# A change to a kernel

A Trainium2 kernel in raw Bass for eight cores. Each change is traced through the code before it is run; then its result is given, and at the end why.

## The inputs

From the reference program:

~~~python
kernel_name = 'mk_recurrent_d1_jaxref_1024_19e06c'
def setup_inputs(seed: int = 0):
    np.random.seed(seed)
    _w = jnp.asarray
    def _L0_attn_setup():
        import jax, jax.numpy as jnp
        import numpy as np
        EMBED_DIM = 1024
        NUM_HEADS = 16
        CONTEXT = 250
        MAX_PERIOD = 10000.0
        HEAD_DIM = EMBED_DIM // NUM_HEADS
        def _apply_rope(q, k):
            B, H, T, D = q.shape
            ds = jnp.arange(D // 2, dtype=jnp.float32)
            freqs = jnp.exp(ds * (-np.log(MAX_PERIOD) * 2.0 / D))
            ts = jnp.arange(T, dtype=jnp.float32)
            ang = ts[:, None] * freqs[None, :]
            cos = jnp.cos(ang)
            sin = jnp.sin(ang)
            def rot(x):
                xr = x.reshape(B, H, T, D // 2, 2)
                xa, xb = (xr[..., 0], xr[..., 1])
                ya = xa * cos - xb * sin
                yb = xa * sin + xb * cos
                return jnp.stack([ya, yb], axis=-1).reshape(B, H, T, D)
            return (rot(q), rot(k))
        key = jax.random.key(seed)
        k1, k2, k3 = jax.random.split(key, 3)
        B, T = (2, 2048)
        query = jax.random.normal(k1, (B, T, EMBED_DIM), jnp.float32)
        in_proj_w = jax.random.normal(k2, (3 * EMBED_DIM, EMBED_DIM), jnp.float32) * EMBED_DIM ** (-0.5)
        out_proj_w = jax.random.normal(k3, (EMBED_DIM, EMBED_DIM), jnp.float32) * EMBED_DIM ** (-0.5)
        return {'query': query, 'in_proj_w': in_proj_w, 'out_proj_w': out_proj_w}
    _L0_attn_in = _L0_attn_setup()
    def _L0_ffn_setup():
        import jax, jax.numpy as jnp
        import numpy as np
        import math
        D_IN = 1024
        FEATURES = (4096, 4096, 1024)
        BATCH, SEQ = (8, 2048)
        def _conn_dense(kernel_bool, x):
            w = jnp.where(kernel_bool, jnp.float32(1.0), jnp.float32(-1.0))
            return x @ w
        key = jax.random.key(seed)
        kx, kk0, kk1, kk2 = jax.random.split(key, 4)
        x = jax.random.normal(kx, (BATCH, SEQ, D_IN), dtype=jnp.float32)
        k0 = jax.random.randint(kk0, (2 * D_IN, FEATURES[0]), 0, 2).astype(jnp.bool_)
        k1 = jax.random.randint(kk1, (FEATURES[0], FEATURES[1]), 0, 2).astype(jnp.bool_)
        k2 = jax.random.randint(kk2, (FEATURES[1], FEATURES[2]), 0, 2).astype(jnp.bool_)
        s0 = jnp.asarray(1.0 / math.sqrt(2 * D_IN), dtype=jnp.float32)
        s1 = jnp.asarray(1.0 / math.sqrt(FEATURES[0]), dtype=jnp.float32)
        s2 = jnp.asarray(1.0 / math.sqrt(FEATURES[1]), dtype=jnp.float32)
        return {'x': x, 'k0': k0, 'k1': k1, 'k2': k2, 's0': s0, 's1': s1, 's2': s2}
    _L0_ffn_in = _L0_ffn_setup()
    _d = {
        "L0_attn_query": _L0_attn_in["query"],
        "L0_attn_in_proj_w": _L0_attn_in["in_proj_w"],
        "L0_attn_out_proj_w": _L0_attn_in["out_proj_w"],
        "L0_ffn_k0": _L0_ffn_in["k0"],
        "L0_ffn_k1": _L0_ffn_in["k1"],
        "L0_ffn_k2": _L0_ffn_in["k2"],
        "L0_ffn_s0": _L0_ffn_in["s0"],
        "L0_ffn_s1": _L0_ffn_in["s1"],
        "L0_ffn_s2": _L0_ffn_in["s2"],
    }
    _x0 = _d["L0_attn_query"]
    _d["L0_attn_query"] = jax.random.normal(jax.random.fold_in(jax.random.key(seed), 1), (8, 2048, 1024), dtype=_x0.dtype)
    del _x0
    return _d
~~~

## The kernel

This version passes the check below. Parts that the changes do not touch are left out, as marked.

~~~python
import numpy as np
import ml_dtypes
import concourse.bass as bass
import concourse.mybir as mybir
from concourse.bass_utils import run_bass_kernel_spmd
F32 = mybir.dt.float32
F16 = mybir.dt.float16
BF16 = mybir.dt.bfloat16
F8 = mybir.dt.float8e4
U8 = mybir.dt.uint8
U16 = mybir.dt.uint16
U32 = mybir.dt.uint32
# ... lines 13 to 16 left out
NB = 4
# ... lines 18 to 31 left out
F0_FROM = 2
F0_ROUNDS = ["q k 1 6 7 2 5 v 4 3".split()] + ["1 6 q 7 2 5 k 4 v 3".split()] * 7
# ... lines 34 to 40 stand in the diff
LN_SLOT = [4, 17, 30, 43]
WP_ORDER = [("qk", 0), ("qk", 1), ("qk", 2), ("qk", 3), ("v", 0), ("v", 1), ("qk", 4), ("qk", 5), ("qk", 6),
            ("v", 2), ("v", 3), ("qk", 7)]
# ... lines 44 to 51 left out
def build_nc():
# ... lines 53 to 58 left out
    dk2 = nc.dram_tensor("k2", [4, 2, 128, 4096], U8, kind="ExternalInput")
# ... lines 60 to 65 left out
    dw0 = nc.dram_tensor("w0s", [8, 128, 4096], U8, kind="Internal")
    dw0t = nc.dram_tensor("w0t", [8, 128, 4096], U8, kind="Internal")
# ... lines 68 to 77 left out
    ringA = sbuf("ringA", [128, 8 * 4096], U8)
    ringF = [ringA[:, i * 4096:(i + 1) * 4096] for i in range(8)]
    ringP = [sbuf(f"ringP{i}", [128, 4096], U8) for i in range(4)]
# ... lines 81 to 104 left out
    first = [at(f"first{i}", [128, 4096], U8, h2, i * 8192 + 4096) for i in range(4)]
# ... lines 106 to 117 left out
    ps = [nc.alloc_psum_tensor(f"ps{i}", [128, 512], F32) for i in range(8)]
    def sem(name):
        return nc.alloc_semaphore(name)
# ... lines 121 to 129 left out
    s_pst = [sem(f"dma_P_store{i}") for i in range(4)]
    s_dst = [sem(f"dma_D_store{i}") for i in range(4)]
# ... lines 132 to 135 left out
    s_w2 = sem("dma_w2_store")
# ... lines 137 to 139 left out
    s_ob = [sem(f"dma_ob{i}") for i in range(4)]
    s_out = [sem(f"dma_out{i}") for i in range(4)]
# ... lines 142 to 149 stand in the diff
    d_s20 = sem("dve_f0_s2")
    d_s30 = sem("dve_f0_s3")
    d_c220 = sem("dve_f0_c22")
# ... lines 153 to 159 stand in the diff
    p_f0 = sem("pe_f0")
    p_w = sem("pe_product")
    p_qk = sem("pe_qk")
    p_v = sem("pe_v")
# ... lines 164 to 229 left out
    def ft_unit(t):
        G, u = divmod(t, 14)
# ... lines 232 to 234 left out
    def av_bank(b, c):
        if b == 0:
            return 7
        G, u = divmod(6 * c + 9, 14)
        return ft_bank(G, 1 if 4 <= u < 10 else 6, 1)
    def m0_no(b, g):
# ... lines 241 to 248 stand in the diff
        return (4 if b else 3) + 2 * j + hh
# ... lines 250 to 263 left out
    for (qi, i), slot in K2_SLOT.items():
        ring_add(("k2", qi, i), slot)
# ... lines 266 to 280 left out
    for n, key in enumerate(ring_seq):
# ... lines 282 to 285 left out
    def ring_tile(key):
        return ringF[ring[key][0]]
# ... lines 288 to 302 left out
    q_count, p_stores, p_seen = {}, [0] * 4, {}
# ... lines 304 to 346 left out
    def ring_key_free(key):
        kind = key[0]
        if kind == "a":
            g = key[1]
            return [(p_f0, 4 * g + 4), (s_dst[g % 4], 16 * (g // 4 + 1))]
# ... lines 352 to 362 left out
        if kind == "k2":
# ... lines 364 to 370 left out
            return [(p_w, f2_done(0, 1, 3))]
# ... lines 372 to 378 stand in the diff
        return [(p_w, f2_done(key[1], 1, key[2]))]
    with nc.Block() as block:
        @block.sync
        def _(e):
# ... lines 383 to 389 left out
            def load_seq(n):
                key = ring_seq[n]
                if key[0] == "d":
                    if key[1] == 1:
                        e.wait_ge(s_dst[key[2] % 4], 16 * 2)
# ... lines 395 to 401 stand in the diff
                    if m in RAW:
                        load(key, dk1.ap()[g, RAW[m]])
                    else:
                        load(key, dw1.ap()[g, TSUM[m]])
                else:
                    _k, b, m, i = key
                    if m in RAW:
                        load(key, dk2.ap()[RAW[m], i])
                    else:
                        load(key, dw2.ap()[TSUM[m], i])
            def load_r(g, qi):
                load(("r", g, qi), dk1.ap()[g, qi])
            def prob_transpose(b, s):
                c, h = divmod(s, 2)
# ... lines 416 to 420 left out
            def h2_transpose(b, t):
                G, m, c = ft_unit(t)
                if b >= F0_FROM and G == 0:
# ... lines 424 to 437 left out
            def load_q(b, kind, j):
                t = WO_TILE[j] if kind == "wo" else wp_tile(kind, j)
                if kind == "qk":
                    if j >= 2:
                        e.wait_ge(p_qk, 16 * b + 2 * (j - 2) + 2)
                    else:
                        e.wait_ge(p_op, 8 * b - (0 if j else 2))
                elif kind == "v":
                    if j >= 2:
# ... lines 447 to 454 stand in the diff
                    e.wait_ge(p_qk, 16 * b + 16)
                else:
                    e.wait_ge(p_v, 8 * b + 8)
                if b == 1 or b == 2 and kind != "wo":
                    e.wait_ge(s_pst[t], 16 * p_seen[(b, kind, j)])
# ... lines 460 to 478 stand in the diff
                cols = slice(b * 512, (b + 1) * 512)
# ... lines 480 to 485 left out
            for g in range(8):
                if g >= 5:
                    e.wait_ge(p_f0, [12, 15, 19][g - 5])
# ... lines 489 to 499 left out
            for b in range(NB):
                base = base_of.get(b, 0)
                fbase = base + (16 if b >= F0_FROM else 8)
                if b >= F0_FROM:
                    for r in range(8):
                        if r < 6:
                            load_q(b, "qk", r + 2)
                        load_seq(base + 8 + 2 * r)
                        load_seq(base + 9 + 2 * r)
                        if r == 3:
                            load_q(b, "v", 2)
                            load_q(b, "v", 3)
                    for j in range(4):
                        load_q(b, "wo", j)
# ... lines 514 to 529 stand in the diff
                        if t >= 2:
                            h2_transpose(b, t - 2)
# ... lines 532 to 542 stand in the diff
                        elif pos == 5 and g + 2 < 8:
                            load_r(g + 2, 1)
# ... lines 545 to 553 left out
                    if b == 0:
                        for i in k2_at.get(t, []):
                            load(("k2",) + k2_seq[i], dk2.ap()[k2_seq[i][0], k2_seq[i][1]])
                if b + 1 < NB:
                    load_tables(b + 1)
                if b == 0:
                    for n in range(8):
                        load_seq(n)
# ... lines 562 to 566 left out
                    e.wait_ge(s_w2, 16 * 4)
# ... lines 568 to 578 left out
            for n in range(8):
                tt, fh = out_tile(NB - 1, n)
# ... lines 581 to 587 left out
        def _(e):
# ... lines 589 to 600 left out
            def store_p(b, n):
# ... lines 602 to 604 left out
                e.dma_start(dwb.ap()[wp_row(kind, j)], ringP[t][:].bitcast(BF16)).then_inc(s_pst[t], 16)
            def store_t(g, which):
                if which == 0:
                    e.wait_ge(v_t1, g + 1)
                    e.dma_start(dw1.ap()[g, 0], ring_tile(("r", g, 1))[:]).then_inc(s_t1[g % 2], 16)
# ... lines 610 to 613 left out
                    e.wait_ge(v_t3, g + 1)
                    e.dma_start(dw1.ap()[g, 2], x3_tile(g)[:]).then_inc(s_t3[g % 2], 16)
# ... lines 616 to 621 stand in the diff
                e.dma_start(xb[:], dx.ap()[t * 128:(t + 1) * 128, :]).then_inc(s_x, 16)
            def load_wo(j):
# ... lines 624 to 635 left out
                e.dma_start(ringP[t][:].bitcast(BF16), dwp.ap()[wp_row("wo", j)]).then_inc(s_P[t], 16)
            def store_w2(w, i):
                if w == 0:
                    e.wait_ge(v_t1w, i + 1)
                    src, s = quad(h1, "s3"), s_w2
                elif w == 1:
                    e.wait_ge(a_t2w, i + 1)
                    src, s = quad(h1, "s4"), s_w2
                elif w == 2:
                    e.wait_ge(v_t3w, i + 1)
                    e.dma_start(dw2.ap()[2, i], ring_tile(("k2", 1, i))[:]).then_inc(s_w2a, 16)
                    return
                else:
                    e.wait_ge(a_t4w, i + 1)
                    e.dma_start(dw2.ap()[3, i], ring_tile(("k2", 2, i))[:]).then_inc(s_w2b, 16)
                    return
                e.dma_start(dw2.ap()[w, i], src[:, i * 2048:(i + 1) * 2048].bitcast(U8)).then_inc(s, 16)
            def load_ob(b, n):
                tt, fh = out_tile(b, n)
# ... lines 655 to 665 left out
            def store_out(b, n):
                tt, fh = out_tile(b, n)
# ... lines 668 to 672 left out
            def keep(g):
                e.wait_ge(v_d0, g + 1)
                e.dma_start(dw0.ap()[g], ring_tile(("a", g))[:]).then_inc(s_dst[g % 4], 16)
# ... lines 676 to 712 left out
            for j in range(4):
                t = WO_TILE[j]
                e.wait_ge(s_P[t], 16)
                e.dma_start(dwb.ap()[wp_row("wo", j)], ringP[t][:].bitcast(BF16)).then_inc(s_pst[t], 16)
# ... lines 717 to 729 left out
            for b in range(1, NB):
                if b == 1:
                    load_stage(1, 2)
                    load_stage(1, 3)
                    for n in range(KEPT0):
# ... lines 735 to 747 stand in the diff
                    if b + 1 < NB:
# ... lines 749 to 752 left out
        def _(e):
# ... lines 754 to 768 left out
            def f0_unit(b, g, u):
# ... lines 770 to 782 left out
                for kc in range(8):
                    col = (u * 8 + kc) * 128
                    ins = e.matmul(ps[bk][:], w[:, col:col + 128], xn[:, kc * 512:kc * 512 + 512],
                                   start=kc == 0, stop=kc == 7)
                ins.then_inc(p_f0, 1)
                bank_free[bk] = (a_f0, 32 * b + k + 1)
            def f0_product(b, g, m):
# ... lines 790 to 796 left out
                if g == 0 and m == 6:
                    e.wait_ge(v_xs, 4 * (b - F0_FROM) + 4)
# ... lines 799 to 802 left out
                dt, tt = [ring_tile((k, b, g))[:].bitcast(F8) for k in "dt"]
                for fc in range(2):
                    for kc in range(4):
                        if m in F0_RAW:
                            kh, k2 = F0_RAW[m]
# ... lines 808 to 814 stand in the diff
                            o = (k2 * 4 + kc) * 512 + th * 256
                            a = xn[:, o:o + 256]
                        else:
                            a = xs[m][:, kc * 256:kc * 256 + 256]
                        ins = e.matmul(ps[bk][:, fc * 256:fc * 256 + 256], w, a,
                                       start=fresh and fc == 0 and kc == 0, stop=fc == 1 and kc == 3,
# ... lines 821 to 824 left out
            def wait_p(b, kind, j):
                n = WP_ORDER.index((kind, j)) if kind != "wo" else 0
                if kind == "wo" and b == 0:
                    e.wait_ge(s_P[WO_TILE[j]], 16)
                elif kind != "wo" and (b == 0 or b == 1 and n < KEPT0):
                    e.wait_ge(a_cast, cast_no(b, n))
                else:
                    t = WO_TILE[j] if kind == "wo" else wp_tile(kind, j)
                    e.wait_ge(s_Q[t], 16 * q_count[(b, kind, j)])
            def qk_unit(b, g, isk):
                bk = 3 + isk
                wait_bank(bk)
                wait_p(b, "qk", g)
                w = ringP[wp_tile("qk", g)][:].bitcast(BF16)
                for kc in range(8):
                    col = (isk * 8 + kc) * 128
                    ins = e.matmul(ps[bk][:], w[:, col:col + 128], xn[:, kc * 512:kc * 512 + 512],
                                   start=kc == 0, stop=kc == 7)
                ins.then_inc(p_qk, 1)
                bank_free[bk] = (v_rope, 16 * b + 2 * g + isk + 1)
            def v_unit(b, g):
                half, tt = divmod(g, 4)
# ... lines 847 to 854 left out
                ins.then_inc(p_v, 1)
# ... lines 856 to 892 left out
            def unit(b, t):
# ... lines 894 to 906 left out
                if G == 0 and c == 0:
                    if m == 1:
                        e.wait_ge(a_f0, 32 * b + (29 if b >= F0_FROM else 30))
                    elif m == 2:
# ... lines 911 to 918 stand in the diff
                    e.wait_ge(d_s2, w_no + 1)
# ... lines 920 to 926 left out
                for kc in range(16):
                    ins = e.matmul(ps[bk][:], a[:, kc * 256 + c * 128:kc * 256 + c * 128 + 128], w[:, :, kc, :],
                                   start=fresh and kc == 0, stop=kc == 15, skip_group_check=True)
# ... lines 930 to 936 left out
            def product(g, m):
# ... lines 938 to 964 left out
                for fc in range(2):
                    for kc in range(16):
                        col = (fc * 16 + kc) * 128
# ... lines 968 to 1014 left out
                            w = ring_tile(("k2", {7: 1, 4: 2, 3: 3}[m], i))[:].bitcast(F8)
# ... lines 1016 to 1035 left out
            def outproj(b, n):
                tt, fh = out_tile(b, n)
# ... lines 1038 to 1040 left out
                for j in (2 * fh, 2 * fh + 1):
                    wait_p(b, "wo", j)
# ... lines 1043 to 1090 left out
        def _(e):
            def ln_inv(t):
                o = 16 * (t % 2)
                e.wait_ge(v_stat, t + 1)
                e.activation(lnst[:, o + 14:o + 15], lnst[:, o + 13:o + 14], AF.Ln, bias=eps[:]).then_inc(a_ln, 1)
                e.wait_ge(a_ln, t + 1)
                e.activation(lnst[:, o + 15:o + 16], lnst[:, o + 14:o + 15], AF.Exp, scale=-0.5).then_inc(a_inv, 1)
# ... lines 1098 to 1102 left out
            def cast(b, n):
# ... lines 1104 to 1106 left out
                if j >= 2:
                    if kind == "qk":
                        e.wait_ge(p_qk, 16 * b + 2 * (j - 2) + 2)
                    else:
                        e.wait_ge(p_v, 8 * b + 4)
                elif b:
                    e.wait_ge(p_op, 8 if j else 4)
                if p_seen[(b, kind, j)]:
                    e.wait_ge(s_pst[t], 16 * p_seen[(b, kind, j)])
                e.copy(ringP[t][:].bitcast(BF16), stage[n % 4][:]).then_inc(a_cast, 1)
            def f0_evict(b, g, u):
                k = 4 * g + u
                kh, fc = divmod(u, 2)
                e.wait_ge(p_f0, 32 * b + k + 1)
                dst = h1[:, 0:16384].rearrange("p (kh th kc n) -> p kh th kc n", kh=2, th=2, kc=16)[:, kh, :, 2 * g + fc]
                e.activation(dst, ps[k % 3][:].rearrange("p (th n) -> p th n", th=2), AF.Relu,
                             scale=sg[:, 0:1]).then_inc(a_f0, 1)
            def v_evict(b, j):
                e.wait_ge(p_v, 8 * b + j + 1)
                half, tt = divmod(j, 4)
                e.copy(vv[(4 * b + tt) % 6][:, half * 512:half * 512 + 512],
                       ps[7 if b >= F0_FROM else 5 + j % 2][:]).then_inc(a_v, 1)
            def f0m_evict(b, g, m):
# ... lines 1130 to 1135 left out
                if m == 2:
                    e.wait_ge(p_m0, m0_done(b, g, 2))
                    name, part = "a11", ps[0]
                elif m == 5:
                    e.wait_ge(d_c220, n + 1)
                    name, part = "a22", s1[par]
                elif m == 4:
                    e.wait_ge(d_c210, n + 1)
                    name, part = "a21", s3[par]
                elif m == 3:
                    e.wait_ge(d_c120, n + 1)
                    name, part = "a12", s2[par]
                else:
                    return
# ... lines 1150 to 1158 stand in the diff
                n = 32 * b + 2 * s + j
                f = first_col(b, i)
                if j == 0 and 16 * b + s >= 2:
                    e.wait_ge(*(pt_done(b, s - 2) if s >= 2 else pt_done(b - 1, s + 14)))
                for hh in range(2):
# ... lines 1164 to 1166 left out
                    col = 2 * (n % 4) + hh
                    e.activation(dst, src, AF.Exp, bias=mng[:, col:col + 1], scale=-1.0,
                                 accum_out=sums[:, col:col + 1]).then_inc(a_exp, 1)
# ... lines 1170 to 1174 left out
            def ft_evict(b, t):
# ... lines 1176 to 1183 left out
                elif m == 2:
# ... lines 1185 to 1187 left out
                    e.activation(s3h[c][:], ps[ft_bank(G, 2, c)][:], AF.Relu, scale=sg[:, 1:2]).then_inc(a_c11, 1)
                elif m == 4:
                    e.wait_ge(d_c21, w_no + 1)
                    e.activation(s1h[c][:], s1[c][:], AF.Relu, scale=sg[:, 1:2]).then_inc(a_r21, 1)
                elif m == 5:
                    e.wait_ge(d_c22, w_no + 1)
                    e.activation(s3h[c][:], s3[c][:], AF.Relu, scale=sg[:, 1:2]).then_inc(a_r22, 1)
                elif m == 3:
                    e.wait_ge(d_c12, w_no + 1)
                    e.activation(s2h[c][:], s2[c][:], AF.Relu, scale=sg[:, 1:2]).then_inc(a_r12, 1)
            def f1_evict(b, g, m):
# ... lines 1199 to 1205 left out
                elif m == 2:
                    e.wait_ge(p_w, f1_done(b, g, 2))
                    e.activation(h2_part("a11", g), ps[0][:], AF.Relu, scale=sg[:, 1:2]).then_inc(a_c11, 1)
                elif m == 5:
                    e.wait_ge(d_c22, w_no + 1)
                    e.activation(h2_part("a22", g), s3[par][:], AF.Relu, scale=sg[:, 1:2]).then_inc(a_r22, 1)
                elif m == 4:
                    e.wait_ge(d_c21, w_no + 1)
                    e.activation(h2_part("a21", g), s1[par][:], AF.Relu, scale=sg[:, 1:2]).then_inc(a_r21, 1)
                elif m == 3:
                    e.wait_ge(d_c12, w_no + 1)
                    e.activation(h2_part("a12", g), s2[par][:], AF.Relu, scale=sg[:, 1:2]).then_inc(a_r12, 1)
            def t_cast(g, which, half):
                cols = slice(half * 2048, half * 2048 + 2048)
                if which == 2:
                    t, s, bias, scale = x2_tile(g), a_t2, 3.0, -2.0
                else:
                    t, s, bias, scale = ring_tile(("r", g, 2)), a_t4, -4.0, 2.0
# ... lines 1224 to 1226 left out
            def silu(b, m, c, src):
# ... lines 1228 to 1232 left out
                e.activation(gb[n % 2][:], src, AF.Silu, scale=fin[:]).then_inc(s, 1)
            def w2_cast(which, i):
                if which == 2:
                    w, s, bias, scale = quad(h1, "s4")[:, i * 2048:(i + 1) * 2048].bitcast(U8), a_t2w, 3.0, -2.0
                else:
                    w, s, bias, scale = ring_tile(("k2", 2, i))[:], a_t4w, -4.0, 2.0
                e.wait_ge(v_x4w, i + 1)
                e.activation(w.bitcast(F8), w, AF.Copy, bias=bias, scale=scale, saturate=False).then_inc(s, 1)
            e.wait_ge(g_set, 3)
            e.activation(lnst[:, 30:31], eps[:], AF.Ln, bias=eps[:])
# ... lines 1243 to 1246 left out
            ln_evict(3)
# ... lines 1248 to 1253 stand in the diff
                            if kind == "v":
                                v_evict(b, r)
                            elif kind.isdigit():
                                f0m_evict(b, r, int(kind))
# ... lines 1258 to 1263 stand in the diff
                        cast(b, done)
                        done += 1
# ... lines 1266 to 1268 left out
                for t in range(57):
# ... lines 1270 to 1273 left out
                    g, pos = divmod(t, 7)
                    s, r = divmod(t, 3)
# ... lines 1276 to 1278 left out
                        av_evict(b, (t - 9) // 6)
# ... lines 1280 to 1289 stand in the diff
                        elif g + 1 < 8:
# ... lines 1291 to 1316 left out
        def _(e):
            own = 0
            def mark(ins):
                nonlocal own
                ins.then_inc(v_own, 1)
                own += 1
            def settle():
                e.wait_ge(v_own, own)
# ... lines 1325 to 1333 left out
            def ln_norm(t, buf):
# ... lines 1335 to 1346 left out
                e.tensor_scalar(dst[:], buf[:], lnst[:, o + 12:o + 13], lnst[:, o + 15:o + 16],
                                op0=ALU.subtract, op1=ALU.mult).then_inc(v_xn, 1)
# ... lines 1349 to 1372 left out
            def wsum(g, q):
                r = [ring_tile(("r", g, qi))[:] for qi in range(4)]
                x3, x2, y = x3_tile(g)[:], x2_tile(g)[:], y_tile(g)[:]
                if q == 1:
# ... lines 1377 to 1380 left out
                    elif g <= 2:
                        e.wait_ge(p_qk, 16)
                        e.wait_ge(s_pst[g % 2], 16 * seen0[g % 2])
# ... lines 1384 to 1387 left out
                    e.tensor_tensor(x3.bitcast(U16), r[1].bitcast(U16), r[3].bitcast(U16),
                                    op=ALU.subtract).then_inc(v_x3, 1)
                elif q == 2:
# ... lines 1391 to 1393 left out
                    if g == 1:
                        e.wait_ge(p_v, 8)
                        e.wait_ge(s_pst[2], 16 * seen0[2])
# ... lines 1397 to 1400 left out
                    e.tensor_tensor(x2.bitcast(U16), x3.bitcast(U16), r[0].bitcast(U16),
                                    op=ALU.subtract).then_inc(v_x2, 1)
# ... lines 1403 to 1405 left out
                elif q == 3:
# ... lines 1407 to 1409 left out
                    if g == 1:
                        e.wait_ge(s_pst[3], 16 * seen0[3])
# ... lines 1412 to 1415 left out
                    e.tensor_tensor(r[2].bitcast(U16), r[2].bitcast(U16), x2.bitcast(U16),
                                    op=ALU.add).then_inc(v_x4, 1)
# ... lines 1418 to 1428 left out
            def rope(b, g, isk):
# ... lines 1430 to 1433 left out
                e.wait_ge(p_qk, n + 1)
                if n >= 2:
                    e.wait_ge(v_rope, n - 1)
                mark(e.stream_shuffle(sw[:], bank[:], swmask))
                mark(e.tensor_mul(tr[:], bank[:], cosb[:]))
                e.wait_ge(v_own, own - 1)
                mark(e.tensor_mul(sw[:], sw[:], sinb[:]))
                settle()
                e.tensor_add(dst, tr[:], sw[:]).then_inc(v_rope, 1)
            def h1_sums(b, g):
                cols = slice(g * 512, (g + 1) * 512)
                a11, a21, a12, a22, t2, t3, t4 = [quad(h1, n)[:, cols]
                                                  for n in ("a11", "a21", "a12", "a22", "s2", "s3", "s4")]
                e.wait_ge(a_f0, 32 * b + 4 * g + 4)
                if b == 1 and g == 0:
                    e.wait_ge(s_w2, 16 * 4)
                mark(e.tensor_sub(t3, a11, a21))
                settle()
                mark(e.tensor_add(a21, a21, a22))
                settle()
                mark(e.tensor_sub(t2, a21, a11))
                settle()
                e.tensor_sub(t4, t2, a12).then_inc(v_h1, 1)
            def h1_bulk(b, first, last):
# ... lines 1458 to 1463 stand in the diff
                settle()
                e.tensor_sub(t2, a21, a11).then_inc(v_h1, last - first + 1)
            def h1_s4(b):
                e.wait_ge(v_h1, 8 * b + 8)
                e.tensor_sub(quad(h1, "s4"), quad(h1, "s2"), quad(h1, "a12")).then_inc(v_s4, 1)
            def token_sums(b):
# ... lines 1470 to 1472 left out
                n = 4 * (b - F0_FROM)
# ... lines 1474 to 1481 left out
            def f0m_combine(b, g, m):
# ... lines 1483 to 1500 left out
                elif m == 4:
                    e.wait_ge(d_c220, n + 1)
# ... lines 1503 to 1531 stand in the diff
                a11, a21, a12, a22 = [quad(h2, n) for n in ("a11", "a21", "a12", "a22")]
# ... lines 1533 to 1535 left out
                if b == 0:
                    for s in (a_c11, a_r21, a_r22):
                        e.wait_ge(s, wg(b, 6 + part // 3) + 1)
                else:
                    for q in ("c11", "c21", "c22"):
                        for c in range(2):
                            e.wait_ge(*hT_done(b, 2 + part // 3, q, c))
                if part == 0:
                    e.wait_ge(p_w, done(1))
                    mark(e.tensor_sub(t3[:, cols], a11[:, cols], a21[:, cols]))
                elif part == 1:
                    settle()
                    mark(e.tensor_add(a21[:, cols], a21[:, cols], a22[:, cols]))
                elif part == 2:
                    settle()
                    e.wait_ge(p_w, done(2))
                    mark(e.tensor_sub(t2[:, cols], a21[:, cols], a11[:, cols]))
# ... lines 1553 to 1596 left out
            def rowmax(b, s, j):
# ... lines 1598 to 1602 left out
                for hh in range(2):
                    e.wait_ge(p_sc, 2 * n + hh + 1)
                    col = 2 * (n % 4) + hh
                    e.tensor_tensor_reduce(Tb[n % 2][:, hh * 384 + f:hh * 384 + 384],
                                           ps[score_bank(b, j, hh)][:, f:384],
                                           mask[:, f:384], scale=-0.125, scalar=3.0e38, op0=ALU.add,
                                           op1=ALU.min, accum_out=mng[:, col:col + 1]).then_inc(v_ttr, 1)
            def scale_p(b, s, j):
# ... lines 1611 to 1617 left out
                for hh in range(2):
                    pr = Pb[s % 2][:, (2 * j + hh) * 384 + f:(2 * j + hh) * 384 + 384]
                    col = 2 * (n % 4) + hh
# ... lines 1621 to 1631 left out
            def w2_raw(qi, i, area, m):
                e.wait_ge(p_w, f1_done(0, 7, m))
                ring_wait(e, ("k2", qi, i))
                return e.tensor_scalar(quad(h1, area)[:, i * 2048:(i + 1) * 2048].bitcast(U32),
                                       ring_tile(("k2", qi, i))[:].bitcast(U32), 7, 0xB8B8B8B8,
                                       op0=ALU.logical_shift_left, op1=ALU.bitwise_xor)
            def w2_t1(i):
                r11, r12 = ring_tile(("k2", 0, i))[:], ring_tile(("k2", 1, i))[:]
                ring_wait(e, ("k2", 1, i))
# ... lines 1641 to 1647 left out
            def w2_x(i):
                r11, r12, r21, r22 = [ring_tile(("k2", qi, i))[:] for qi in range(4)]
                x2 = quad(h1, "s4")[:, i * 2048:(i + 1) * 2048]
                ring_wait(e, ("k2", 3, i))
# ... lines 1652 to 1655 left out
                e.tensor_tensor(r21.bitcast(U16), r21.bitcast(U16), x2.bitcast(U16), op=ALU.add).then_inc(v_x4w, 1)
            def w2_t3(i):
                r12, r22 = ring_tile(("k2", 1, i))[:], ring_tile(("k2", 3, i))[:]
# ... lines 1659 to 1681 left out
            settle()
            mark(e.tensor_scalar(fin[:], sc[:, 2:3], sab[:, 1:2], sab[:, 0:1], op0=ALU.mult, op1=ALU.mult))
            settle()
            mark(e.tensor_scalar_mul(fin[:], fin[:], 4.0 / H2_SCALE))
            settle()
            e.tensor_scalar_mul(sg[:, 1:2], sg[:, 1:2], H2_SCALE).then_inc(v_scal, 1)
            for b in range(NB):
# ... lines 1689 to 1692 left out
                if b >= F0_FROM:
                    for r in range(8):
                        for kind in F0_ROUNDS[r]:
                            if kind in "qk":
# ... lines 1697 to 1700 left out
                            elif kind in "67543":
                                f0m_combine(b, r, int(kind))
# ... lines 1703 to 1710 stand in the diff
                    if b == 0 and r == 7:
                        wsum(0, 3)
# ... lines 1713 to 1718 stand in the diff
                        for g in {3: (0, 1), 4: (2,), 5: (3,), 6: (4, 5), 7: (6,)}.get(r, ()):
                            h1_sums(b, g)
                    if b == 0 and r >= 5:
                        for q in {5: (1,), 6: (2,), 7: ()}[r]:
                            wsum(0, q)
# ... lines 1724 to 1731 stand in the diff
                    for i in range(4):
                        e.wait_ge(s_out[i], 16 * 2 * b)
                for t in range(56):
                    g, pos = divmod(t, 7)
# ... lines 1736 to 1741 left out
                    s, r = divmod(t, 3)
# ... lines 1743 to 1752 left out
                    elif t < 54:
                        G, m, _c = ft_unit(t + 2 - t % 2)
# ... lines 1755 to 1766 stand in the diff
                    for j in range(4):
                        n = 4 * (b + 1) + j
# ... lines 1769 to 1825 left out
def _prep(L0_attn_query, L0_attn_in_proj_w, L0_attn_out_proj_w,
# ... lines 1827 to 1832 left out
    wo = wout.reshape(2, 512, 2, 4, 128).transpose(0, 2, 4, 3, 1).reshape(4, 128, 2048)
# ... lines 1834 to 1841 left out
    k2 = np.ascontiguousarray(np.asarray(L0_ffn_k2)).view(np.uint8)
    k2 = np.ascontiguousarray(
# ... lines 1844 to 1869 left out
~~~

## The check

Each version is built for the chip and then run in the instruction-level simulator with its race detector on. The run must end, and the outputs must be finite and agree with the reference within bounds. A version can fail by a data race, a semaphore race, a deadlock, NaN or inf, wrong values, a read of memory that it has not written, or a refusal by the build. The simulator fills memory that was never written with NaN and refuses most reads of bytes that still belong to an earlier tile. The race detector takes semaphore waits and drains, with what follows from them, as order. Queue order serves between TensorE's matmuls and transposes, except in the row-tile case below; on another engine it does not order a compute instruction's write after an earlier compute instruction's read, whatever the distance. It also counts as data races, when nothing orders them, two engines on one PSUM bank and 32-partition quadrant, reads included; two matmuls from different row tiles of one tiling mode into one bank and quadrant; and two Pool instructions in which different Q7 cores both read or both write the same 16 partitions, the cores being counted from each operand's start partition. A wait on an engine's compute instruction covers its earlier compute instructions. Most reads of SBUF or PSUM bytes last written under another tensor's name are refused, padding included.

## Change 1, to the kernel above

~~~diff
--- before.py
+++ after.py
@@ -34,7 +34,7 @@
 F0_ORDERS = [[int(i) for i in r if i.isdigit()] for r in F0_ROUNDS]
 F0_BANK = {1: 0, 2: 0, 6: 1, 5: 2, 3: 2, 7: 5, 4: 6}
 F0_RAW = {1: (0, 0), 2: (0, 1), 3: (1, 1)}
-F0_T = {5: 0, 7: 1, 6: 2, 4: 3}
+F0_T = {5: (1, 0), 6: (0, 0), 7: (1, 1), 4: (0, 1)}
 FIRST_F = 8
 ROUNDS = [["f q f k f".split()] * 4 + ["f q f v k f v".split()] * 3 + ["f q v f k v f".split()]]
 ROUNDS += [["f q f k f".split()] * 4 + ["f q f v k f v".split()] * 4] * (NB - 1)
@@ -142,8 +142,7 @@
     s_fin = [sem(f"dma_last_out{i}") for i in range(4)]
     s_pt = [[sem(f"dma_probT{i}_{h}") for h in range(2)] for i in range(2)]
     s_xT = sem("dma_xT")
-    s_dl = [sem(f"dma_D_again{i}") for i in range(2)]
-    s_t0 = [sem(f"dma_D_sums_store{i}") for i in range(2)]
+    s_t0 = [sem(f"dma_D_sums_store{i}") for i in range(8)]
     p_m0 = sem("pe_f0_product")
     a_s10 = sem("act_f0_s1")
     a_t0 = sem("act_D_sums")
@@ -153,7 +152,6 @@
     d_c210 = sem("dve_f0_c21")
     d_c120 = sem("dve_f0_c12")
     v_xs = sem("dve_token_sums")
-    v_dy = sem("dve_D_bytes")
     v_dx = sem("dve_D_sums")
     v_s4 = sem("dve_h1_S4")
     s_hT = {q: [sem(f"dma_h2T_{q}_{c}") for c in range(2)] for q in ("c11", "c21", "c22", "c12")}
@@ -241,8 +239,6 @@
         return 8 * (b - F0_FROM) + g
     def m0_done(b, g, m):
         return 7 * m0_no(b, g) + F0_ORDERS[g].index(m) + 1
-    def d_tiles(g):
-        return ringP[2 * (g % 2)], ringP[2 * (g % 2) + 1]
     def hT_done(b, G, q, c):
         return s_hT[q][c], 16 * (4 * (b - 1) + G + 1)
     def score_bank(b, j, hh):
@@ -372,7 +368,7 @@
         if kind in "dt" and key[1] >= F0_FROM:
             return [(p_m0, m0_done(key[1], key[2], 3))]
         if kind == "d":
-            return [(p_f0, 32 * key[1] + 4 * key[2] + 4)]
+            return [(s_t0[key[2]], 16)]
         if kind == "f1":
             _k, b, g, m = key
             return [(p_w, ft_done(b, g // 2, m, 1))]
@@ -395,7 +391,7 @@
                     load(key, dw0.ap()[key[2]])
                 elif key[0] == "t":
                     if key[1] == F0_FROM:
-                        e.wait_ge(s_t0[key[2] % 2], 16 * 4)
+                        e.wait_ge(s_t0[key[2]], 16)
                     load(key, dw0t.ap()[key[2]])
                 elif key[0] == "f1":
                     _k, b, g, m = key
@@ -447,8 +443,6 @@
                         e.wait_ge(p_v, 8 * b + 4)
                     else:
                         e.wait_ge(p_op, 8 * b - (0 if j else 2))
-                elif b == 1:
-                    e.wait_ge(s_t0[t // 2], 16 * 4)
                 elif t == 0:
                     e.wait_ge(p_qk, 16 * b + 14)
                 elif t == 1:
@@ -460,19 +454,6 @@
                 if b == 2:
                     e.wait_ge(s_pst[t], 16 * p_stores[t])
                 e.dma_start(ringP[t][:].bitcast(BF16), dwb.ap()[wp_row(kind, j)]).then_inc(s_Q[t], 16)
-            def load_d(g):
-                if g < 2:
-                    e.wait_ge(p_qk, 32)
-                    e.wait_ge(p_v, 16)
-                    if g == 0:
-                        for i in range(4):
-                            e.wait_ge(s_dst[i], 16 * 2)
-                else:
-                    e.wait_ge(v_dx, 2 * (g - 1))
-                if g < 2:
-                    for i in (2 * g, 2 * g + 1):
-                        e.wait_ge(s_pst[i], 16 * p_seen[(2, "qk" if i < 2 else "v", i % 2)])
-                e.dma_start(d_tiles(g)[0][:], dw0.ap()[g]).then_inc(s_dl[g % 2], 16)
             def load_tables(b):
                 if b:
                     e.wait_ge(a_av, 8 * b)
@@ -514,16 +495,17 @@
                 elif b:
                     load_seq(base + 8)
                     load_seq(base + 9)
-                    for r in range(8):
-                        if r in (1, 2, 3, 5, 6, 7):
-                            load_seq(base + 8 + [0, 2, 3, 4, 0, 5, 6, 7][r])
-                        if 4 <= r < 6:
-                            load_q(b, "qk", r + 2)
-                        if r == 5:
-                            load_q(b, "v", 2)
-                            load_q(b, "v", 3)
-                    load_d(0)
-                    load_d(1)
+                    load_q(b, "qk", 6)
+                    load_seq(base + 10)
+                    load_seq(base + 11)
+                    load_q(b, "qk", 7)
+                    load_q(b, "v", 2)
+                    load_q(b, "v", 3)
+                    load_seq(base + 12)
+                    for j in range(4):
+                        load_q(b, "wo", j)
+                    for n in range(13, 16):
+                        load_seq(base + n)
                 for t in range(58 if b else 57):
                     g, pos = divmod(t, 7)
                     if b:
@@ -532,11 +514,6 @@
                             if t % 2 == 0:
                                 load_seq(fbase + 6 + t)
                                 load_seq(fbase + 7 + t)
-                        if b == 1 and t % 5 == 2 and 12 <= t < 42:
-                            load_d((t - 2) // 5)
-                        if b == 1 and t == 46:
-                            for j in range(4):
-                                load_q(b, "wo", j)
                     elif g < 8:
                         if pos == 1 and g + 2 < 8:
                             load_r(g + 2, 0)
@@ -616,6 +593,9 @@
                 else:
                     e.wait_ge(a_t4, 2 * g + 2)
                     e.dma_start(dw1.ap()[g, 3], ring_tile(("r", g, 2))[:]).then_inc(s_t4[g % 2], 16)
+            def store_d(g):
+                e.wait_ge(a_t0, 3 * g + 3)
+                e.dma_start(dw0t.ap()[g], ring_tile(("d", 1, g))[:]).then_inc(s_t0[g], 16)
             def load_x(t):
                 if t > 4:
                     e.wait_ge(v_xn, t)
@@ -735,13 +715,17 @@
                         store_p(1, n)
                         if n + 4 < KEPT0:
                             load_stage(1, n + 4)
+                        if n == 1:
+                            store_d(0)
+                            store_d(1)
+                    for g in range(2, 6):
+                        store_d(g)
                 if b + 1 < NB:
                     for j in range(4):
                         load_x(4 * (b + 1) + j)
-                        if b == 1:
-                            for g in (2 * j, 2 * j + 1):
-                                e.wait_ge(a_t0, 3 * g + 3)
-                                e.dma_start(dw0t.ap()[g], d_tiles(g)[1][:]).then_inc(s_t0[g % 2], 16)
+                        if b == 1 and j == 0:
+                            for g in (6, 7):
+                                store_d(g)
                 for n in range(4):
                     load_ob(b, n)
                 for n in range(8):
@@ -808,7 +792,8 @@
                             col = ((kh * 2 + fc) * 8 + k2 * 4 + kc) * 128
                             w = dt[:, col:col + 128]
                         else:
-                            col = F0_T[m] * 1024 + (fc * 4 + kc) * 128
+                            kh, k2 = F0_T[m]
+                            col = ((kh * 2 + fc) * 8 + k2 * 4 + kc) * 128
                             w = tt[:, col:col + 128]
                         if m in (1, 2, 4):
                             th, k2 = {1: (0, 0), 2: (0, 1), 4: (1, 1)}[m]
@@ -911,8 +896,8 @@
                         e.wait_ge(a_f0, 32 * b + 32)
                     elif m == 6:
                         e.wait_ge(v_h1, 8 * b + 8)
-                    elif m == 3 and b >= F0_FROM:
-                        e.wait_ge(v_s4, b - F0_FROM + 1)
+                    elif m == 3:
+                        e.wait_ge(v_s4, b)
                 if m == 2:
                     e.wait_ge(a_s1, w_no + 1)
                 elif m == 7:
@@ -1150,9 +1135,13 @@
                 e.activation(quad(h1, name)[:, g * 512:(g + 1) * 512], part[:], AF.Relu,
                              scale=sg[:, 0:1]).then_inc(a_f0, 1)
             def d_cast(g, part):
-                a, z, scale, bias = [(0, 2048, 2.0, -16.0), (2048, 3072, 2.0, -12.0), (3072, 4096, -2.0, 16.0)][part]
-                t = d_tiles(g)[1][:, a:z]
-                e.wait_ge(v_dx, 2 * g + (1 if part == 0 else 2))
+                t = ring_tile(("d", 1, g))[:]
+                scale, bias = [(2.0, -16.0), (2.0, -12.0), (-2.0, 16.0)][part]
+                if part == 0:
+                    t = t[:, 2048:4096]
+                else:
+                    t = t[:, 0:2048].rearrange("p (f z n) -> p f z n", f=2, z=2)[:, :, part - 1]
+                e.wait_ge(v_dx, g + 1)
                 e.activation(t.bitcast(F8), t, AF.Copy, bias=bias, scale=scale, saturate=False).then_inc(a_t0, 1)
             def exps(b, s, j):
                 i = 2 * (s % 2) + j
@@ -1248,6 +1237,11 @@
             e.wait_ge(v_scal, 1)
             for b in range(NB):
                 done = 0
+                sums_due = {(0, i): [(0, i)] for i in range(3)}
+                sums_due.update({(1, i): [(1, i)] for i in range(3)})
+                sums_due[(4, 0)], sums_due[(4, 1)], sums_due[(4, 2)] = [(2, 0), (2, 1)], [(2, 2), (3, 0)], [(3, 1), (3, 2)]
+                sums_due.update({(5, i): [(4, i)] for i in range(3)})
+                sums_due.update({(7, i): [(5, i)] for i in range(3)})
                 if b >= F0_FROM:
                     for r in range(8):
                         for kind in F0_ROUNDS[r]:
@@ -1258,6 +1252,10 @@
                 for kind, r, j in phase_a(b) if b < F0_FROM else ():
                     if kind == "f":
                         f0_evict(b, j // 4, j % 4)
+                        if b == 1 and r >= 0:
+                            if (r, j - 8 - 3 * r) in sums_due:
+                                for dg, part in sums_due[(r, j - 8 - 3 * r)]:
+                                    d_cast(dg, part)
                     if kind == "v":
                         v_evict(b, j)
                     if b < 2 and done < WP_CASTS[b][r] and (r >= 0 or j >= 4):
@@ -1280,10 +1278,9 @@
                     for j in range(4):
                         if b + 1 < NB and t == LN_SLOT[j] + 1:
                             ln_inv(4 * (b + 1) + j)
-                    if b == 1 and 7 <= t < 47:
-                        dg, part = divmod(t - 7, 5)
-                        if part < 3:
-                            d_cast(dg, part)
+                    if b == 1 and t in (1, 2):
+                        for part in range(3):
+                            d_cast(5 + t, part)
                     if b == 0 and g < 8:
                         if pos < 2:
                             t_cast(g, 4, pos)
@@ -1458,6 +1455,8 @@
                 cols = slice(first * 512, last * 512 + 512)
                 a11, a21, a22, t2, t3 = [quad(h1, n)[:, cols] for n in ("a11", "a21", "a22", "s2", "s3")]
                 e.wait_ge(a_f0, 32 * b + 4 * last + 4)
+                if b == 1 and first == 0:
+                    e.wait_ge(s_w2, 16 * 4)
                 mark(e.tensor_sub(t3, a11, a21))
                 settle()
                 mark(e.tensor_add(a21, a21, a22))
@@ -1503,29 +1502,22 @@
                     e.tensor_add(s3[par][:], s3[par][:], bank[:]).then_inc(d_c210, 1)
                 elif m == 3:
                     e.tensor_sub(s2[par][:], s2[par][:], bank[:]).then_inc(d_c120, 1)
-            def d_sums(g, part):
-                dt, tt = d_tiles(g)
-                y = dt[:].bitcast(U16).rearrange("p (c f z n) -> p c f z n", c=2, f=2, z=2)
+            def d_sums(g):
+                d = ring_tile(("d", 1, g))[:]
+                y = d.bitcast(U16).rearrange("p (c f z n) -> p c f z n", c=2, f=2, z=2)
                 y11, y12, y21, y22 = y[:, 0, :, 0], y[:, 1, :, 0], y[:, 0, :, 1], y[:, 1, :, 1]
-                x1, x3, x2, x4 = [tt[:, i * 1024:(i + 1) * 1024].bitcast(U16).rearrange("p (f n) -> p f n", f=2)
-                                  for i in range(4)]
-                if part == 0:
-                    e.wait_ge(s_dl[g % 2], 16 * (g // 2 + 1))
-                    e.tensor_scalar(dt[:].bitcast(U32), dt[:].bitcast(U32), 6, 0x03030303,
-                                    op0=ALU.logical_shift_right, op1=ALU.bitwise_and).then_inc(v_dy, 1)
-                    e.wait_ge(v_dy, 2 * g + 1)
-                    e.tensor_scalar(y12, y12, 0x0808, None, op0=ALU.bitwise_or).then_inc(v_dy, 1)
-                elif part == 1:
-                    e.wait_ge(v_dy, 2 * g + 2)
-                    if g >= 2:
-                        e.wait_ge(s_t0[g % 2], 16 * (g // 2))
-                    mark(e.tensor_tensor(x1, y12, y11, op=ALU.subtract))
-                    mark(e.tensor_tensor(x3, y12, y22, op=ALU.subtract))
-                    settle()
-                    mark(e.tensor_tensor(x2, x3, y11, op=ALU.subtract))
-                else:
-                    settle()
-                    e.tensor_tensor(x4, x2, y21, op=ALU.add).then_inc(v_dx, 2)
+                e.wait_ge(p_f0, 32 + 4 * g + 4)
+                mark(e.tensor_scalar(d.bitcast(U32), d.bitcast(U32), 6, 0x03030303,
+                                     op0=ALU.logical_shift_right, op1=ALU.bitwise_and))
+                settle()
+                mark(e.tensor_scalar(y12, y12, 0x0808, None, op0=ALU.bitwise_or))
+                settle()
+                mark(e.tensor_tensor(y22, y12, y22, op=ALU.subtract))
+                mark(e.tensor_tensor(y12, y12, y11, op=ALU.subtract))
+                settle()
+                mark(e.tensor_tensor(y11, y22, y11, op=ALU.subtract))
+                settle()
+                e.tensor_tensor(y21, y11, y21, op=ALU.add).then_inc(v_dx, 1)
             def h2_sums(part, b):
                 n = 6 if b else 7
                 cols = slice(0, n * 512) if part < 3 else slice(n * 512, 4096)
@@ -1703,8 +1695,9 @@
                         if r == 5:
                             h1_bulk(b, 0, 3)
                 for r in range(8) if b < F0_FROM else ():
-                    if b and r != 5:
-                        h1_sums(b, [0, 1, 2, 3, 4, 0, 5, 6][r])
+                    if b and r == 0:
+                        d_sums(0)
+                        d_sums(1)
                     rope(b, r, 0)
                     if b == 0 and r in (0, 4, 5):
                         conv0({0: 3, 4: 6, 5: 7}[r])
@@ -1713,6 +1706,10 @@
                     rope(b, r, 1)
                     if b == 0 and r == 7:
                         wsum(0, 5)
+                    if b and r in (2, 3, 4, 6, 7):
+                        d_sums({2: 2, 3: 3, 4: 4, 6: 5, 7: 6}[r])
+                    if b and r == 5:
+                        h1_bulk(b, 0, 3)
                     if b == 0 and r in (1, 2):
                         conv0({1: 4, 2: 5}[r])
                     if b == 0:
@@ -1724,8 +1721,11 @@
                 if b and b < F0_FROM:
                     conv(("f1", b, 0, 1))
                     conv(("f1", b, 1, 1))
-                if b < F0_FROM:
+                if b == 0:
                     h1_sums(b, 7)
+                elif b == 1:
+                    h1_bulk(b, 4, 7)
+                    d_sums(7)
                 if b == 0:
                     e.wait_ge(s_mask, 16)
                 else:
@@ -1755,12 +1755,8 @@
                         conv(("f1", b, 2 * G + t % 2, m))
                     if b >= F0_FROM and t == 1:
                         h1_bulk(b, 4, 7)
-                    if b >= F0_FROM and t == 6:
+                    if b and t == 6:
                         h1_s4(b)
-                    if b == 1 and 4 <= t < 44:
-                        dg, part = divmod(t - 4, 5)
-                        if part < 3:
-                            d_sums(dg, part)
                     if b and t == 54:
                         for i in range(2):
                             conv(("f2", b, 1, i))
~~~

### Trace

1. Diff, in order.
 - `F0_T` becomes (kh, k2) pairs.
 - `s_dl` goes, `s_t0` grows from 2 to 8, `v_dy` goes.
 - `d_tiles` (ringP) goes.
 - A "d" ring key is freed by `s_t0[g]` instead of `p_f0`; "t" loads wait `s_t0[g] >= 16`.
 - `load_q` loses its b == 1 branch; `load_d` goes.
 - The sync queue of block 1 has a new load order, with "wo" loads early.
 - `store_d(g)` writes `dw0t` from ring tile ("d",1,g).
 - `f0_product` takes its column from (kh, k2).
 - `unit` waits `v_s4 >= b` at m == 3.
 - `d_cast` works on the ring tile, placed by `sums_due` and at t = 1, 2.
 - `h1_bulk` waits `s_w2` at b == 1.
 - `d_sums(g)` works in place on the ring tile.
 - Block 1 uses `h1_bulk` and `h1_s4` instead of `h1_sums`.

2. Layout. `f0_unit` reads column `(u * 8 + kc) * 128` with `kh, fc = divmod(u, 2)`. The U16 view "(c f z n)" has c = kh, f = fc, z = k2 and n = 256 (512 bytes, 4 kc). So y12 is kh 1, k2 0, and x1 stays there; x3 is left in y22 at (1,1), x2 in y11 at (0,0), x4 in y21 at (0,1). `F0_T` gives 5:(1,0), 7:(1,1), 6:(0,0), 4:(0,1), which agrees with the old order x1, x3, x2, x4 for 5, 7, 6, 4. `d_cast` gives bytes 2048:4096 (x1, x3) bias -16, z = 0 (x2) bias -12, z = 1 (x4) scale -2 bias 16, as before. Values hold if the instructions run one after another.

3. Does DVE write a d tile while PE still reads it? `e.wait_ge(p_f0, 32 + 4 * g + 4)` gives 36 for g = 0, 48 for g = 3, 64 for g = 7. These are the counts after group g's four units of block 1. A wait on a PE instruction covers its earlier ones. Closed. The earlier reader `keep` of block 0 names key "a", whose tiles are freed through `s_dst`.

4. Are the in-place operations of `d_sums` ordered among themselves? Take g = 0:
 - shift and mask of the whole tile, marked; `settle()`.
 - `y12 |= 0x0808`, marked; `settle()`.
 - `mark(e.tensor_tensor(y22, y12, y22, op=ALU.subtract))`: reads y12, y22; writes y22.
 - `mark(e.tensor_tensor(y12, y12, y11, op=ALU.subtract))`: reads y12, y11; writes y12.
 - `settle()`, then y11 = y22 - y11; `settle()`, then y21 = y11 + y21.

 The third instruction reads y12, and the fourth overwrites the same bytes. `mark` only does `then_inc(v_own, 1)`; it issues no wait. The nearest `settle()` lies before the third and after the fourth. So between the read of y12 and its overwrite there is no semaphore wait and no drain. Could queue order serve? The check grants that between TensorE instructions only, and says that on another engine it does not order a write after an earlier read. The Trainium skill's VectorE page says the pipeline flush after an op is a start-to-start gap, not a data-visibility fence. Does an in-instruction overlap save it? No: the pair is two instructions. The old code wrote x1 and x3 to a separate ringP tile, so its pair of marked subtractions had y12 as a common input and no write to it. `h1_sums` shows the contrast: it puts `settle()` between the read of a21 for t3 and the write of a21. This pair is unordered for g = 0, and likewise for g = 3 and g = 7, on every schedule.

5. Other places. Round 0 of block 1: `d_sums(0)`, `d_sums(1)` need `p_f0 >= 40`. FIRST_F = 8 units precede the rounds, so PE reaches 40 without rope, given ACT evictions. ACT's first cast comes after `f0_evict` of j = 8 and waits `v_dx >= 1`. No cycle there. Between consecutive calls, d(1) writes another tile than d(0).

6. Later casts: (4,0) needs `v_dx >= 3`, from `d_sums(2)` at r = 2; (4,1) needs 4, from r = 3; (5,i) needs 5, from r = 4 (f unit 19 belongs to round 3); (7,i) needs 6, from r = 6; t = 1 and t = 2 need 7 and 8, from r = 7 and after the rounds. `v_dx` rises 1 to 8 in order of g. Consistent.

7. `a_t0`: three casts per g in order 0..7, so `3 * g + 3` is 3 for g = 0 and 24 for g = 7. `store_d` runs in the same order. Each `s_t0[g]` gets one 16, waited as 16 by the "t" load and the key release. No semaphore race seen.

8. Sync queue: `load_seq(base + 8)` onward reuses ring slots. If those held d tiles, base + 10 and base + 11 wait on stores fed by the casts of round 4, before "qk" 7 is needed in round 7. "wo" loads follow base + 12 and wait for printed counts of block 1's q, k and v units. `d_sums(7)` comes after the two convs, whose loads are base + 8 and base + 9 if the order is as it looks. The slot table is left out; the printed lines show no cycle.

9. `v_h1` in block 1: `h1_bulk(0,3)` adds 4, `h1_bulk(4,7)` adds 4, giving 16; `h1_s4` waits 16 and makes `v_s4` 1. Blocks 2 and 3 make it 2 and 3, so `v_s4 >= b` matches. The old wait on `s_w2` before writing s3 and s4 is kept in `h1_bulk` with first == 0, and `h1_s4` follows on the same engine.

10. Weighing. The layout, counts and order of phases hold up. The unsettled overwrite of y12 after its read in `d_sums` is certain on every schedule and met at the first call, early in block 1. The simulated values may well be right, but the race detector has no wait or drain to order the pair. The forecast is a data race on the ring tile ("d", 1, 0).

Verdict before the run: it fails with a data race (chance of passing: 6 in 100).

### Result

The version passed the check.

## Why change 1 passed

A near version failed with a data race:

~~~text
RaceCondition: Single-core race (core 0)
READ(ringA) without proper synchronization with prior op WRITE(ringA) which is Activation instruction #271, but this READ is only synchronized with Activation instructions through #270. The current op is SDMA packets on SWDGE queue 0 (qPoolDynamic) engines 0,1,2,3,4,5,6,7,8,9,10,11,12,13,14,15 (#111 on engine 0).
Prior Instruction I-12946 : ACT Activation out=[dt.float8e4@ringA_set+8192:[[32768, 128], [1024, 2], [1, 512]]] in=[dt.uint8@ringA_set+8192:[[32768, 128], [1024, 2], [1, 512]], -12, 2, 0] func=ActivationFunctionType.Copy  update:S[act_D_sums]++1
[cut]
~~~

From that version to this one:

~~~diff
--- before.py
+++ after.py
@@ -1254,6 +1254,6 @@
                         f0_evict(b, j // 4, j % 4)
                         if b == 1 and r >= 0:
-                            if (r, j % 3) in sums_due:
-                                for dg, part in sums_due[(r, j % 3)]:
+                            if (r, j - 8 - 3 * r) in sums_due:
+                                for dg, part in sums_due[(r, j - 8 - 3 * r)]:
                                     d_cast(dg, part)
                     if kind == "v":
~~~

The easiest place to break is the count that releases `store_d`. `e.wait_ge(a_t0, 3 * g + 3)` counts casts without naming them, so Activation must issue all three parts of each g, in any order among themselves, before any part of the next g. The key `j - 8 - 3 * r` keeps that order: eight units come first and three per round, so round r runs j = 8 + 3r to 10 + 3r and the key is 0, 1, 2.

In the near version `j % 3` runs 2, 0, 1 in every round. In rounds 0, 1, 5 and 7 this only permutes one tile's three casts. In round 4 it makes the order (3,1), (3,2), (2,0), (2,1), (2,2), (3,0). `store_d(2)` waits for 9, which is the six casts of g = 0 and 1 plus (3,1), (3,2), (2,0). The next cast is (2,1), with bias -12, scale 2 and the two-by-512 pattern: exactly the printed Activation #271, against a read synchronised through #270.

The other accesses hold. The `p_f0` wait precedes the in-place sums, `v_dx` precedes each cast, and `s_t0[g]` precedes the "t" load. The deciding rule, from the code and the message, is that a compute instruction's count vouches for the instruction that made it and that engine's earlier compute instructions, and for none that the engine issues later.

The trace in hindsight. The forecast went wrong at step 4's pair: "This pair is unordered for g = 0, and likewise for g = 3 and g = 7, on every schedule". The pair is `mark(e.tensor_tensor(y22, y12, y22, op=ALU.subtract))` then the overwrite of y12. The check's wording on a write after an earlier read does point that way, yet the run reports nothing. The fourth instruction itself reads y12, element for element where it writes; likely that read replaces the third's in the detector's record, though nothing printed confirms it. On the chip, the Trainium skill's PSUM page says that VectorE's queue is strict FIFO, so the earlier read probably leads (inferred, not run). Step 4 treated the stated rule as certain without asking how a same-engine read directly before the write is recorded. Step 10's certainty and its forecast of a race rest on that and fall with it.

Step 7 reached the right order, "three casts per g in order 0..7", but did not derive it: step 6 walked the keys of `sums_due`, and no step evaluated j - 8 - 3 * r over a whole round. Round 4's mixed list was the place to do so. Steps 3, 5, 6 and 9 recount correctly.

To carry over. Where several instructions feed one counting semaphore and a consumer waits for 3 * g + 3, write out the issue order over every round, above all a round whose schedule mixes two tiles, and check which instruction makes the awaited count.
